# A change to a kernel

A Trainium2 kernel in Tile. Each change is traced through the code before it is run; then its result is given, and at the end why.

## The kernel

This version passes the check below. Parts that the changes do not touch are left out, as marked.

~~~python
from contextlib import ExitStack
import concourse.bass as bass
import concourse.tile as tile
from concourse import mybir
from concourse.bass import ds
from concourse.masks import make_identity
from concourse._compat import with_exitstack
F32 = mybir.dt.float32
I32 = mybir.dt.int32
AF = mybir.ActivationFunctionType
OP = mybir.AluOpType
AX = mybir.AxisListType
PSUM = bass.MemoryType.PSUM
DRAM = bass.MemoryType.DRAM
P = 128
EPS = 1e-5
OOB = 65536.0
def bcast_rows(ap, n):
    return bass.AP(tensor=ap.tensor, offset=ap.offset, ap=[[0, P], [1, n]])
@with_exitstack
def gnn_moe_kernel(ctx: ExitStack, tc: tile.TileContext, x, src, dst, wlT, b_l, wrT, gamma, beta,
                   wg1, bg1, wg2, bg2, w1, b1, g1T, be1T, w2, b2, g2T, be2T, w3, b3, out):
    nc = tc.nc
    N, D = x.shape
    NE = src.shape[0]
    E, _, H = w1.shape
    GH = wg1.shape[1]
    KD = D // P
    KH = H // P
    NT = -(-N // P)
    NP = NT * P
    BK = 32
    BL = -(-NE // (P * BK))
    NC = BK * BL
    TRASH = NP
    ROWS = TRASH + P
    W = D + 1
    KS = 18
    TG = P // KS
    NG = -(-NT // TG)
    LEN = NC + KS + 1
    assert D == 512 and H == 256 and N < OOB and ROWS < OOB and LEN * P < 1 << 24
    def rows(t):
        return min(P, N - t * P)
    const = ctx.enter_context(tc.tile_pool(name="const", bufs=1))
    dram = ctx.enter_context(tc.tile_pool(name="dram", bufs=1, space=DRAM))
    xn_d = dram.tile([NP, D], F32, name="xn_d")
    agg_d = dram.tile([ROWS, W], F32, name="agg_d")
    d_d = dram.tile([NP, D], F32, name="d_d")
    src_p = dram.tile([LEN, P], I32, name="src_p")
    dst_p = dram.tile([LEN, P], I32, name="dst_p")
    NQ = -(-NT // 7)
    ends = [-(-NT * q // NQ) for q in range(NQ + 1)]
    groups = [list(range(ends[q], ends[q + 1])) for q in range(NQ)]
    GMAX = max(len(g) for g in groups)
    SLOTS = (2 * N + E * (P - 1)) // P
    upto = [min(N, ends[q + 1] * P) for q in range(NQ)]
    done = [max(0, -(-(2 * n - E * (P - 1)) // P)) for n in upto[:-1]] + [SLOTS]
    RW = D + 16
    assert 1 + E <= RW - D
    xs_d = dram.tile([SLOTS + 1, P, RW], F32, name="xs_d")
    z_d = dram.tile([NT // 2, P, D], F32, name="z_d")
    identx = const.tile([P, P + 2], F32, name="identx")
    nc.vector.memset(identx[:, 0:1], 0.0)
    nc.vector.memset(identx[:, P + 1:], 0.0)
    ident = identx[:, 1:P + 1]
    make_identity(nc, ident)
    ones = const.tile([P, P], F32, name="ones")
    nc.vector.memset(ones, 1.0)
    mhalf = const.tile([P, KD], F32, name="mhalf")
    nc.vector.memset(mhalf, -0.5)
    mr = const.tile([P, NT, 2], F32, name="mr")
    nm = const.tile([P, NT], F32, name="nm")
    bn_a = const.tile([P, D], F32, name="bn_a")
    bn_b = const.tile([P, D], F32, name="bn_b")
    w1s = const.tile([P, KD, E, H], F32, name="w1s")
    w2s = const.tile([P, KH, E, H], F32, name="w2s")
    w3s = const.tile([P, KH, E, D], F32, name="w3s")
    b1s = const.tile([P, E, H], F32, name="b1s")
    b2s = const.tile([P, E, H], F32, name="b2s")
    b3s = const.tile([P, E, D], F32, name="b3s")
    gbe = const.tile([P, E, 4, KH], F32, name="gbe")
    wg1s = const.tile([P, KD, GH], F32, name="wg1s")
    bg1s = const.tile([GH, 1], F32, name="bg1s")
    wg2s = const.tile([GH + 1, E], F32, name="wg2s")
    order = const.tile([P, E], F32, name="order")
    expert = const.tile([P, E], F32, name="expert")
    slot = const.tile([P, SLOTS], F32, name="slot")
    tok = const.tile([P, NT], F32, name="tok")
    lower = const.tile([P, P], F32, name="lower")
    seg = const.tile([P, E, GMAX], F32, name="seg")
    seg2 = const.tile([P, 2, E], F32, name="seg2")
    isrow = const.tile([P, 2], F32, name="isrow")
    mr2 = const.tile([P, NT], F32, name="mr2")
    gts = [const.tile([GH + 1, P], F32, name=f"gts{i}") for i in range(2)]
    def route_numbers(pool):
        ints = []
        for f, pattern, base, mult in ((order, [[-1, E]], E, 0), (expert, [[1, E]], 0, 0),
                                       (slot, [[1, SLOTS]], 0, 0), (tok, [[P, NT]], 0, 1),
                                       (lower, [[1, P]], 0, -1)):
            i = pool.tile(list(f.shape), I32, name=f"ints{len(ints)}")
            nc.gpsimd.iota(i, pattern=pattern, base=base, channel_multiplier=mult)
            ints.append((f, i))
        def rest():
            for f, i in ints:
                nc.vector.tensor_copy(f, i)
            nc.vector.tensor_scalar(lower, lower, 0.0, None, op0=OP.is_gt)
            nc.vector.memset(seg, 1.0)
            nc.vector.memset(seg[:, :, 0:1], 0.0)
            nc.vector.memset(seg2, 1.0)
            nc.vector.memset(seg2[:, 1, 0:1], 0.0)
            nc.vector.tensor_scalar(isrow[:, 0:1], tok[:, NT - 1:NT], float(N), None, op0=OP.is_lt)
            nc.vector.tensor_scalar(isrow[:, 1:2], isrow[:, 0:1], -OOB, OOB, op0=OP.mult, op1=OP.add)
            nc.vector.tensor_scalar(mr2, mr[:, :, 1], 1.0, None, op0=OP.add)
            for g in gts:
                nc.vector.memset(g, 1.0)
        return rest
    with ExitStack() as gnn:
        big = gnn.enter_context(tc.tile_pool(name="big", bufs=1))
        edge = gnn.enter_context(tc.tile_pool(name="edge", bufs=1))
        first = ExitStack()
        prep = first.enter_context(tc.tile_pool(name="prep", bufs=1))
        work = first.enter_context(tc.tile_pool(name="rows", bufs=2))
        ps = gnn.enter_context(tc.tile_pool(name="ps", bufs=2, space=PSUM))
        fix = gnn.enter_context(tc.tile_pool(name="fix", bufs=1, space=PSUM))
        guard = tc.manual_schedule()
        guard.__enter__()
        wl = big.tile([P, KD, D], F32, name="wl")
        wr = big.tile([P, KD, D], F32, name="wr")
        gcol = big.tile([P, 3, KD], F32, name="gcol")
        shift = big.tile([P, D], F32, name="shift")
        sumd, sumq = bn_a, bn_b
        NU = -(-NT // 2)
        pairs = [list(range(2 * u, min(2 * u + 2, NT))) for u in range(NU)]
        X = {}
        def x_load(u):
            xt = work.tile([P, 2, D], F32, name="xt", bufs=6)
            n = sum(rows(t) for t in pairs[u])
            if n < P * len(pairs[u]):
                nc.vector.memset(xt[:, len(pairs[u]) - 1, :], 0.0)
            lo = pairs[u][0] * P
            if n >= P:
                k = n // P
                nc.sync.dma_start(xt[:, :k, :], x[lo:lo + k * P, :].rearrange("(j p) d -> p j d", p=P))
            if n % P:
                nc.sync.dma_start(xt[:n % P, n // P, :], x[lo + n // P * P:lo + n, :])
            X[u] = xt
        dst_i = prep.tile([P, NC], I32, name="dst_i")
        pad_i = prep.tile([P, 2, LEN - NC + P], I32, name="pad_i")
        full, tail = divmod(NE, NC)
        top = full // 32 * 32
        even = full // 16 * 16
        nc.vector.memset(dst_i[top:], int(OOB))
        nc.sync.dma_start(dst_i[:even], dst[:even * NC].rearrange("(p e) -> p e", e=NC))
        x_load(0)
        if even < full:
            nc.sync.dma_start(dst_i[even:full], dst[even * NC:full * NC].rearrange("(p e) -> p e", e=NC))
        if tail:
            nc.sync.dma_start(dst_i[full:full + 1, :tail], dst[full * NC:].rearrange("(o e) -> o e", o=1))
        nc.vector.memset(pad_i[:, 0, :], int(OOB))
        nc.vector.memset(pad_i[:, 1, :], 0)
        def copied(j, v, p):
            flat = p[:, :].rearrange("a b -> (a b)")
            n, m = divmod(NE, P)
            nc.sync.dma_start(flat[:n * P].rearrange("(a b) -> a b", b=n), v[:n * P].rearrange("(a b) -> a b", b=n))
            if m:
                nc.sync.dma_start(flat[n * P:NE].rearrange("(o e) -> o e", o=1), v[n * P:].rearrange("(o e) -> o e", o=1))
            n, m = divmod(LEN * P - NE, P)
            nc.sync.dma_start(flat[NE:NE + n * P].rearrange("(p e) -> p e", e=n), pad_i[:, j, :n])
            if m:
                nc.sync.dma_start(flat[NE + n * P:].rearrange("(o e) -> o e", o=1), pad_i[:1, j, :m])
        jrow_i = prep.tile([P, P], I32, name="jrow_i")
        jrow = edge.tile([P, P], F32, name="jrow")
        jrow_p = fix.tile([P, P], F32, name="jrow_p")
        nc.gpsimd.iota(jrow_i, pattern=[[1, P]], base=0, channel_multiplier=0)
        prow_i = prep.tile([P, 1], I32, name="prow_i")
        prow = edge.tile([P, 1], F32, name="prow")
        nc.gpsimd.iota(prow_i, pattern=[[0, 1]], base=0, channel_multiplier=1)
        tile_i = prep.tile([P, TG], I32, name="tile_i")
        nc.gpsimd.iota(tile_i, pattern=[[-KS, TG]], base=0, channel_multiplier=1)
        group_i = prep.tile([P, NG], I32, name="group_i")
        nc.gpsimd.iota(group_i, pattern=[[-TG, NG]], base=0, channel_multiplier=1)
        slot_i = prep.tile([P, TG, KS], I32, name="slot_i")
        nc.gpsimd.iota(slot_i, pattern=[[1, TG], [0, KS]], base=0, channel_multiplier=0)
        numbers = route_numbers(prep)
        NB = NG * TG + 1
        assert NB <= P
        nc.vector.tensor_copy(jrow, jrow_i)
        nc.vector.tensor_copy(jrow_p, jrow_i)
        nc.vector.tensor_copy(prow, prow_i)
        node = prep.tile([P, NB], F32, name="node")
        node_c = prep.tile([P, 1], F32, name="node_c")
        nc.vector.tensor_scalar(node, jrow[:, :NB], float(P), None, op0=OP.mult)
        nc.vector.tensor_scalar(node_c, prow, float(P), None, op0=OP.mult)
        def within(name, i, n, size):
            behind = prep.tile([P, n], F32, name=f"{name}_b")
            of = prep.tile([P, 2, n], F32, name=f"{name}_of")
            nc.vector.tensor_copy(behind, i)
            nc.vector.tensor_scalar(of[:, 0], behind, 0.0, None, op0=OP.is_ge)
            nc.vector.tensor_scalar(of[:, 1], behind, float(size), None, op0=OP.is_lt)
            nc.vector.tensor_mul(of[:, 0], of[:, 0], of[:, 1])
            nc.vector.tensor_mul(of[:, 1], of[:, 0], behind)
            left = prep.tile([P, 1], F32, name=f"{name}_l")
            nc.vector.tensor_reduce(left, of[:, 1], AX.X, OP.add)
            return of, left
        own, in_tile = within("own", tile_i, TG, KS)
        grp, in_group = within("grp", group_i, NG, TG)
        at_q = prep.tile([P, 2], F32, name="at_q")
        nc.vector.tensor_mul(own[:, 1], own[:, 0], jrow[:, :TG])
        nc.vector.tensor_reduce(at_q[:, 1:2], own[:, 1], AX.X, OP.add)
        nc.vector.tensor_copy(at_q[:, 0:1], in_tile)
        nc.vector.tensor_scalar(at_q, at_q, float(P), None, op0=OP.mult)
        off = prep.tile([P, NG], F32, name="off")
        nc.vector.tensor_scalar(off, jrow[:, :NG], float(TG * P), at_q[:, 1:2], op0=OP.mult, op1=OP.add)
        spread = prep.tile([P, P], F32, name="spread")
        nc.vector.memset(spread, 0.0)
        nc.vector.tensor_copy(spread[:, :TG * KS], slot_i.rearrange("p a b -> p (a b)"))
        nc.vector.tensor_scalar(spread[:, :TG * KS], spread[:, :TG * KS], in_group, None, op0=OP.is_equal)
        desc = prep.tile([P, 4], F32, name="desc")
        nc.vector.memset(desc, 0.0)
        samp = prep.tile([P, BK], F32, name="samp")
        cmp = prep.tile([P, NB, BK], F32, name="cmp")
        low = prep.tile([P, NB], F32, name="low")
        at_b = prep.tile([P, 1], F32, name="at_b")
        at_i = prep.tile([P, 1], I32, name="at_i")
        blk_i = prep.tile([P, BL], I32, name="blk_i")
        blk = prep.tile([P, BL], F32, name="blk")
        cnt = prep.tile([P, 1], F32, name="cnt")
        first_e = prep.tile([P, 1], F32, name="first_e")
        by_grp = prep.tile([P, NG], F32, name="by_grp")
        begin_i = prep.tile([P, NG], I32, name="begin_i")
        bad_i = edge.tile([P, 1], I32, name="bad_i")
        dcol = edge.tile([P, NG, P], F32, name="dcol")
        scol = edge.tile([P, NG, P], I32, name="scol")
        def sampled():
            nc.vector.tensor_copy(samp, dst_i.rearrange("p (b l) -> p b l", l=BL)[:, :, BL - 1])
            nc.vector.tensor_tensor(cmp, samp[:, None, :].to_broadcast([P, NB, BK]),
                                    node[:, :, None].to_broadcast([P, NB, BK]), op=OP.is_lt)
            nc.vector.tensor_reduce(low, cmp, AX.X, OP.add)
        def block_of():
            pb = ps.tile([P, 1], F32, name="pt")
            nc.tensor.matmul(pb[:NB], low, ones[:, 0:1], start=True, stop=True)
            nc.vector.tensor_scalar(at_b[:NB], pb[:NB], float(BL), None, op0=OP.mult)
            nc.vector.tensor_copy(at_i[:NB], at_b[:NB])
            nc.gpsimd.indirect_dma_start(
                out=blk_i[:NB], out_offset=None, in_=dst_p[:, :],
                in_offset=bass.IndirectOffsetOnAxis(ap=at_i[:NB, 0:1], axis=1))
        def first_of():
            nc.vector.tensor_copy(blk[:NB], blk_i[:NB])
            nc.vector.tensor_scalar(blk[:NB], blk[:NB], node_c[:NB], None, op0=OP.is_lt, op1=OP.add,
                                    accum_out=cnt[:NB])
            nc.vector.tensor_add(first_e[:NB], at_b[:NB], cnt[:NB])
            nc.vector.tensor_scalar(by_grp[:NB], grp[:NB, 0], first_e[:NB], None, op0=OP.mult)
            pb = ps.tile([P, NG], F32, name="pt")
            nc.tensor.matmul(pb, spread[:NB], by_grp[:NB], start=True, stop=True)
            nc.vector.tensor_scalar(by_grp, pb, at_q[:, 0:1], None, op0=OP.add)
            nc.vector.tensor_copy(begin_i, by_grp)
        SL = {}
        def slots_load(g):
            SL[g] = [prep.tile([P, P], I32, name=n, bufs=2) for n in ("sl_d", "sl_s")]
            for tl, p in zip(SL[g], (dst_p, src_p)):
                nc.gpsimd.indirect_dma_start(
                    out=tl, out_offset=None, in_=p[:, :],
                    in_offset=bass.IndirectOffsetOnAxis(ap=begin_i[:, g:g + 1], axis=1))
        def slots_turn(g):
            sl_d, sl_s = SL.pop(g)
            sf = prep.tile([P, 2, P], F32, name="sf", bufs=2)
            nc.vector.tensor_copy(sf[:, 0], sl_d)
            nc.vector.tensor_scalar(sf[:, 0], sf[:, 0], off[:, g:g + 1], None, op0=OP.subtract)
            nc.vector.tensor_copy(sf[:, 1], sl_s)
            pc = ps.tile([P, 2, P], F32, name="pt")
            for j in range(2):
                nc.tensor.transpose(pc[:, j], sf[:, j], ident)
            nc.vector.tensor_copy(dcol[:, g], pc[:, 0])
            nc.vector.tensor_copy(scol[:, g], pc[:, 1])
        def checked():
            less = cmp.rearrange("p a b -> p (a b)")
            nc.vector.scalar_tensor_tensor(less[:, :NC - 1], dst_i[:, :NC - 1], 0.0, dst_i[:, 1:],
                                           op0=OP.add, op1=OP.is_gt, accum_out=desc[:, 0:1])
            ends_ = prep.tile([P, 2], F32, name="ends_")
            nc.vector.tensor_copy(ends_[:, 0:1], dst_i[:, NC - 1:])
            nc.vector.tensor_copy(ends_[:, 1:2], dst_i[:, 0:1])
            pb = ps.tile([P, 2], F32, name="pt")
            nc.tensor.matmul(pb[:, 0:1], identx[:, 0:P], ends_[:, 0:1], start=True, stop=True)
            nc.tensor.matmul(pb[:NB - 1, 1:2], identx[:NB, 2:NB + 1], first_e[:NB], start=True, stop=True)
            nc.vector.tensor_tensor(desc[:, 1:2], pb[:, 0:1], ends_[:, 1:2], op=OP.is_gt)
            nc.vector.tensor_sub(cnt[:NB - 1], pb[:NB - 1, 1:2], first_e[:NB - 1])
            nc.vector.tensor_scalar(desc[:NB - 1, 2:3], cnt[:NB - 1], KS * P + 0.5, None, op0=OP.is_gt)
            nc.vector.tensor_reduce(desc[:, 3:4], desc[:, 0:3], AX.X, OP.add)
            pu = ps.tile([P, 1], F32, name="pt")
            nc.tensor.matmul(pu, ones, desc[:, 3:4], start=True, stop=True)
            nc.vector.tensor_scalar(bad_i, pu, 0.5, None, op0=OP.is_gt)
        NZ = NT // 2
        XT, Z = {}, {}
        def stats(u):
            for j, t in enumerate(pairs[u]):
                st = work.tile([P, 6], F32, name="st", bufs=4)
                nc.vector.bn_stats(st, X[u][:, j, :])
                nc.vector.bn_aggr(mr[:, t, :], st)
            v = mr[:, pairs[u][0]:pairs[u][-1] + 1, 1]
            nc.vector.tensor_scalar(v, v, EPS, None, op0=OP.add)
            nc.gpsimd.tensor_tensor(v, v, mhalf[:, :len(pairs[u])], op=OP.pow)
        def normed_rows(u):
            lo, hi = pairs[u][0], pairs[u][-1] + 1
            nc.vector.scalar_tensor_tensor(nm[:, lo:hi], mr[:, lo:hi, 0], -1.0, mr[:, lo:hi, 1],
                                           op0=OP.mult, op1=OP.mult)
            for j, t in enumerate(pairs[u]):
                nc.scalar.activation(X[u][:, j, :], X[u][:, j, :], AF.Identity, bias=nm[:, t:t + 1],
                                     scale=mr[:, t, 1:2])
        def rows_store(u):
            lo, n = pairs[u][0] * P, len(pairs[u])
            nc.sync.dma_start(xn_d[lo:lo + n * P, :].rearrange("(j p) d -> p j d", p=P), X[u][:, :n, :])
        def turned(work, rows_):
            pt = ps.tile([P, KD, P], F32, name="pt")
            for k in range(KD):
                nc.tensor.transpose(pt[:, k, :], rows_[:, k * P:(k + 1) * P], ident)
            xT = work.tile([P, KD, P], F32, name="xT")
            nc.scalar.copy(xT, pt)
            return xT
        def product(p, xT, w, start, stop, part=range(KD)):
            for k in part:
                nc.tensor.matmul(p, xT[:, k, :], w[:, k, :], start=start and k == 0, stop=stop and k == KD - 1)
        def shift_of(xT):
            pz = ps.tile([P, D], F32, name="ph")
            product(pz, xT, wr, True, False)
            product(pz, xT, wl, False, True)
            near = work.tile([P, D], F32, name="near", bufs=1)
            nc.scalar.copy(near, pz)
            pm = ps.tile([P, D], F32, name="pa")
            nc.tensor.matmul(pm, ones, near, start=True, stop=True)
            nc.scalar.mul(shift, pm, 1.0 / P)
        def z_of(u):
            xT = XT.pop(u)
            if u == 0:
                shift_of(xT)
            Z[u] = ps.tile([P, D], F32, name="ph")
            product(Z[u], xT, wr, True, True)
        def z_store(u):
            zt = work.tile([P, D], F32, name="zt")
            nc.vector.tensor_sub(zt, Z.pop(u), shift)
            nc.sync.dma_start(z_d[u], zt)
        nc.sync.dma_start(wr, wrT.rearrange("(k p) o -> p k o", p=P))
        x_load(1)
        copied(0, dst, dst_p)
        nc.sync.dma_start(wl, wlT.rearrange("(k p) o -> p k o", p=P))
        x_load(2)
        copied(1, src, src_p)
        x_load(3)
        steps = {3: sampled, 4: block_of, 6: first_of, NU: checked, NU + 1: numbers}
        steps.update({8 + g: (lambda g=g: slots_load(g)) for g in range(NG)})
        turns = {10 + g: g for g in range(NG)}
        for u in range(NU + 3):
            if u and u + 3 < NU:
                x_load(u + 3)
            if 0 <= u - 2 < NZ:
                z_of(u - 2)
            if 0 <= u - 1 < NU:
                normed_rows(u - 1)
            if u < NU:
                stats(u)
            if u in steps:
                steps[u]()
            if u in turns:
                slots_turn(turns[u])
            if 0 <= u - 1 < NZ:
                XT[u - 1] = turned(work, X[u - 1][:, 0, :])
            if 0 <= u - 3 < NZ:
                z_store(u - 3)
            if 0 <= u - 1 < NU:
                rows_store(u - 1)
            if u == 0:
                nc.vector.memset(sumd, 0.0)
                nc.vector.memset(sumq, 0.0)
        first.close()
        second = ExitStack()
        work = second.enter_context(tc.tile_pool(name="chunks", bufs=2))
        def mean_of(cnt):
            rc = work.tile([P, 2], F32, name="rc")
            nc.vector.tensor_scalar(rc[:, 0:1], cnt, 1.0, None, op0=OP.max)
            nc.vector.reciprocal(rc[:, 1:2], rc[:, 0:1])
            return rc[:, 1:2]
        def early(t):
            return t % 2 == 0 and t // 2 < NZ
        def own_load(work, t):
            a = work.tile([P, D], F32, name="xo", bufs=4)
            nc.sync.dma_start(a, z_d[t // 2] if early(t) else xn_d[t * P:(t + 1) * P, :])
            return a
        def summed(work, t, ph, z):
            r = rows(t)
            dt = work.tile([P, D], F32, name="dt", bufs=3)
            if early(t):
                nc.vector.tensor_add(dt, ph, z)
            else:
                nc.vector.tensor_sub(dt, ph, shift)
            sq = fix.tile([P, D], F32, name="sq")
            nc.scalar.activation(sq, dt, AF.Square)
            nc.vector.tensor_add(sumd[:r], sumd[:r], dt[:r])
            nc.vector.tensor_add(sumq[:r], sumq[:r], sq[:r])
            nc.sync.dma_start(d_d[t * P:(t + 1) * P, :], dt)
        later = [lambda i=i, v=v: nc.sync.dma_start(gcol[:, i, :], v.rearrange("(k p) -> p k", p=P))
                 for i, v in enumerate((gamma, beta, b_l))]
        later += [lambda: nc.sync.dma_start(wg1s, wg1.rearrange("(k p) g -> p k g", p=P)),
                  lambda: nc.sync.dma_start(bg1s, bg1.rearrange("(p o) -> p o", o=1)),
                  lambda: nc.sync.dma_start(wg2s[:GH], wg2),
                  lambda: nc.sync.dma_start(wg2s[GH:], bg2.rearrange("(o p) -> o p", o=1))]
        later += [lambda j=j, a=a: nc.sync.dma_start(gbe[:, :, j, :], a.rearrange("p (e k) -> p e k", k=KH))
                  for j, a in enumerate((g1T, be1T, g2T, be2T))]
        later += [lambda k=k: nc.sync.dma_start(w1s[:, k], w1[:, k * P:(k + 1) * P, :].rearrange("e p h -> p e h"))
                  for k in range(KD)]
        later += [lambda k=k: nc.sync.dma_start(w2s[:, k], w2[:, k * P:(k + 1) * P, :].rearrange("e p h -> p e h"))
                  for k in range(KH)]
        later += [lambda k=k: nc.sync.dma_start(w3s[:, k], w3[:, k * P:(k + 1) * P, :].rearrange("e p o -> p e o"))
                  for k in range(KH)]
        later += [lambda b=b, a=a: nc.sync.dma_start(b.rearrange("p e h -> p (e h)"),
                                                     bcast_rows(a, b.shape[1] * b.shape[2]))
                  for b, a in ((b1s, b1), (b2s, b2), (b3s, b3.rearrange("e o -> (e o)")))]
        n_later = len(later)
        SEL, OWN, PH, PA, RC = {}, {}, {}, {}, {}
        def selected(t):
            SEL[t] = work.tile([P, KS, P], F32, name="sel")
            nc.vector.tensor_tensor(SEL[t], jrow_p[:, None, :].to_broadcast([P, KS, P]),
                                    dcol[:, t // TG, (t % TG) * KS:(t % TG + 1) * KS, None].to_broadcast([P, KS, P]),
                                    op=OP.is_equal)
        def counted_edges(t):
            ss = work.tile([P, P], F32, name="ss")
            nc.vector.tensor_reduce(ss, SEL[t].rearrange("p k j -> p j k"), AX.X, OP.add)
            return ss
        def mean_turned(t):
            ag = work.tile([P, D], F32, name="ag", bufs=1)
            nc.scalar.activation(ag, PA.pop(t), AF.Copy, scale=RC.pop(t))
            PA[t] = turned(work, ag)
        def mean_product(t, k):
            if early(t) and k == 0:
                PH[t] = ps.tile([P, D], F32, name="ph")
            product(PH[t], PA[t], wl, early(t), True, [k])
        def own_product(t, k):
            if k == 0:
                PH[t] = ps.tile([P, D], F32, name="ph")
            product(PH[t], OWN[t], wr, True, False, [k])
        def between(t, k):
            if t and k == 2:
                mean_turned(t - 1)
            if k == 3:
                pc = ps.tile([P, 1], F32, name="pt")
                nc.tensor.matmul(pc, ss, ones[:, 0:1], start=True, stop=True)
                RC[t] = mean_of(pc)
                if t + 1 < NT:
                    selected(t + 1)
            if t and k in (5, 7, 9, 11):
                mean_product(t - 1, (k - 5) // 2)
            if t and k == 12:
                summed(work, t - 1, PH.pop(t - 1), OWN.pop(t - 1))
                PA.pop(t - 1)
            if t + 1 < NT and not early(t + 1):
                if k == 12:
                    OWN[t + 1] = turned(work, OWN[t + 1])
                if 14 <= k < 14 + KD:
                    own_product(t + 1, k - 14)
            if k == 13 and t + 3 < NT:
                OWN[t + 3] = own_load(work, t + 3)
            if k == 13:
                while later and len(later) * (NT - 4) > (NT - 5 - t) * n_later:
                    with nc.allow_non_contiguous_dma(reason="a feature to a partition"):
                        later.pop(0)()
        assert KS == 18 and KD == 4
        selected(0)
        for t in range(min(3, NT)):
            OWN[t] = own_load(work, t)
        for t in range(NT):
            ss = counted_edges(t)
            PA[t] = ps.tile([P, D], F32, name="pa")
            for k in range(KS):
                xg = work.tile([P, D], F32, name="xg", bufs=10)
                c = (t % TG) * KS + k
                nc.gpsimd.indirect_dma_start(
                    out=xg, out_offset=None, in_=xn_d[:, :],
                    in_offset=bass.IndirectOffsetOnAxis(ap=scol[:, t // TG, c:c + 1], axis=0))
                nc.tensor.matmul(PA[t], SEL[t][:, k, :], xg, start=(k == 0), stop=(k == KS - 1))
                between(t, k)
            SEL.pop(t)
        mean_turned(NT - 1)
        for k in range(KD):
            mean_product(NT - 1, k)
        summed(work, NT - 1, PH.pop(NT - 1), OWN.pop(NT - 1))
        guard.__exit__(None, None, None)
        second.close()
        second = ExitStack()
        work = second.enter_context(tc.tile_pool(name="other", bufs=2))
        flag = nc.values_load(bad_i[0:1, 0:1], skip_runtime_bounds_check_because="it is 0 or 1")
        with tc.If(flag > 0):
            zero = work.tile([P, D], F32, name="zero", bufs=1)
# ... lines 492 to 495 left out
            before = work.tile([P, P], F32, name="before", bufs=1)
            trash = work.tile([P, 1], F32, name="trash", bufs=1)
            trash_i = work.tile([P, 1], I32, name="trash_i", bufs=1)
# ... lines 499 to 501 left out
            with tc.For_i(0, NC, 1) as i:
                dc = work.tile([P, 1], F32, name="fdc", bufs=1)
                di = work.tile([P, 1], I32, name="fdi", bufs=1)
                sc = work.tile([P, 1], I32, name="fsc", bufs=1)
                with nc.allow_non_contiguous_dma(reason="an edge to a partition"):
                    nc.sync.dma_start(di, dst_p[ds(i, 1), :].rearrange("o p -> p o"))
                    nc.sync.dma_start(sc, src_p[ds(i, 1), :].rearrange("o p -> p o"))
                nc.vector.tensor_copy(dc, di)
                xg = work.tile([P, D], F32, name="xg")
# ... lines 511 to 513 left out
                pd = ps.tile([P, P], F32, name="pt")
                nc.tensor.transpose(pd, dc.to_broadcast([P, P]), ident)
                res = work.tile([P, W], F32, name="res", bufs=1)
                pa = ps.tile([P, D], F32, name="pa")
                m = work.tile([P, P], F32, name="m", bufs=1)
                nc.vector.tensor_scalar(m, pd, dc, None, op0=OP.is_equal, op1=OP.add, accum_out=res[:, D:])
                earlier = work.tile([P, 2], F32, name="earlier", bufs=1)
                mb = work.tile([P, P], F32, name="mb", bufs=1)
                nc.vector.scalar_tensor_tensor(mb, m, 1.0, before, op0=OP.mult, op1=OP.mult,
                                               accum_out=earlier[:, 0:1])
                nc.tensor.matmul(pa, m, xg, start=True, stop=True)
                nc.scalar.copy(res[:, :D], pa)
                fx = work.tile([P, 3], F32, name="fx", bufs=1)
                fi = work.tile([P, 1], I32, name="fi", bufs=1)
# ... lines 528 to 538 left out
            for t in range(NT):
                at = work.tile([P, W], F32, name="at")
# ... lines 541 to 543 left out
                ph = ps.tile([P, D], F32, name="ph")
                if not early(t):
                    product(ph, turned(work, z), wr, True, False)
                product(ph, turned(work, at[:, :D]), wl, early(t), True)
                summed(work, t, ph, z)
        second.close()
        work = gnn.enter_context(tc.tile_pool(name="nodes", bufs=1))
        sums = ps.tile([P, 2, KD], F32, name="pt")
        for i, s in enumerate((sumd, sumq)):
            for k in range(KD):
                nc.tensor.matmul(sums[:, i, k:k + 1], s[:, k * P:(k + 1) * P], ones[:, 0:1],
                                 start=True, stop=True)
        mom = work.tile([P, 4, KD], F32, name="mom")
        mean, var, ta, tb = (mom[:, i] for i in range(4))
# ... lines 558 to 567 left out
        for v, bn in ((ta, bn_a), (tb, bn_b)):
            pr = ps.tile([P, KD, P], F32, name="pa")
# ... lines 570 to 572 left out
    wts = ctx.enter_context(tc.tile_pool(name="wts", bufs=1))
    sb = ctx.enter_context(tc.tile_pool(name="sb", bufs=2))
    ps = ctx.enter_context(tc.tile_pool(name="ps2", bufs=1, space=PSUM))
    t2s = []
    for i in range(2):
        t2s.append(wts.tile([P, GMAX, RW], F32, name=f"t2{i}"))
    state = wts.tile([P, 2, E], F32, name="state0")
    total = wts.tile([P, 2], F32, name="total0")
    nc.vector.memset(state, 0.0)
    nc.vector.memset(total, 0.0)
    listed = wts.tile([P, 2, SLOTS], F32, name="listed")
    nc.vector.memset(listed[:, 0], float(SLOTS))
    nc.vector.memset(listed[:, 1], 0.0)
    def no_tokens(a):
        nc.vector.memset(a, 0.0)
        nc.vector.memset(a[:, D:D + 1], OOB)
        return a
    JOBS = {}
    class Step:
        def __init__(self):
            self.mv = sb.tile([P, 3, 3], F32, name="mv", bufs=6)
            self.used = []
        def stats(self, row, a):
            st = sb.tile([P, 6], F32, name=f"st{row}", bufs=3)
            nc.vector.bn_stats(st, a)
            nc.vector.bn_aggr(self.mv[:, row, 0:2], st)
            self.used.append(row)
            return self.mv[:, row, 1:2], self.mv[:, row, 2:3]
        def scales(self):
            if self.used:
                lo, hi = min(self.used), max(self.used) + 1
                assert hi - lo == len(self.used)
                self.part = self.mv[:, lo:hi]
                nc.vector.tensor_scalar(self.part[:, :, 1], self.part[:, :, 1], EPS, None, op0=OP.add)
                nc.gpsimd.tensor_tensor(self.part[:, :, 1], self.part[:, :, 1], mhalf[:, :hi - lo], op=OP.pow)
        def shifts(self):
            if self.used:
                nc.vector.scalar_tensor_tensor(self.part[:, :, 2], self.part[:, :, 0], -1.0,
                                               self.part[:, :, 1], op0=OP.mult, op1=OP.mult)
                self.used = []
    def normed(out_, in_, scale_shift):
        nc.scalar.activation(out_, in_, AF.Identity, bias=scale_shift[1], scale=scale_shift[0])
    tokens, PL = {}, {}
    def token_load(q, j):
        t = groups[q][j]
        r = rows(t)
        xt = sb.tile([P, D], F32, name="xt", bufs=5)
        dt = sb.tile([P, D], F32, name="dt", bufs=3)
        if r < P:
            nc.vector.memset(xt, 0.0)
        nc.sync.dma_start(xt[:r], x[t * P:t * P + r, :])
        nc.sync.dma_start(dt, d_d[t * P:(t + 1) * P, :])
        tokens[q, j] = xt, dt
    def token_scale(q, j):
        dt = tokens[q, j][1]
        nc.vector.tensor_mul(dt, dt, bn_a)
        nc.vector.tensor_add(dt, dt, bn_b)
    def token_shift(q, j):
        t = groups[q][j]
        xt = tokens[q, j][0]
        nc.scalar.activation(xt, xt, AF.Identity, bias=nm[:, t:t + 1], scale=mr2[:, t:t + 1])
    def token_sum(q, j, step):
        t = groups[q][j]
        r = rows(t)
        xt, dt = tokens[q, j]
        nc.vector.scalar_tensor_tensor(xt, dt, 0.0, xt, op0=OP.max, op1=OP.add)
        w = nc.sync.dma_start(out[t * P:t * P + r, :], xt[:r])
        tc.declare_no_dep(w.ins, group="added", reason="rows that no expert has seen yet")
        tokens[q, j] = xt, step.stats(0, xt)
    def token_norm(q, j):
        xt, ss = tokens[q, j]
        normed(t2s[q % 2][:, j, :D], xt, ss)
    def token_turn(q, j):
        pt = ps.tile([P, KD, P], F32, name="pt", bufs=3)
        for k in range(KD):
            nc.tensor.transpose(pt[:, k, :], t2s[q % 2][:, j, k * P:(k + 1) * P], ident)
        tt = sb.tile([P, KD, P], F32, name="tt")
        nc.scalar.copy(tt, pt)
        tokens[q, j] = tt
    def token_gate(q, j):
        tt = tokens.pop((q, j))
        pg = ps.tile([GH, P], F32, name="pg")
        for k in range(KD):
            nc.tensor.matmul(pg, wg1s[:, k, :], tt[:, k, :], start=(k == 0), stop=(k == KD - 1))
        g = gts[j % 2]
        nc.scalar.activation(g[:GH], pg, AF.Gelu, bias=bg1s)
        tokens[q, j] = g
    def token_logits(q, j):
        g = tokens.pop((q, j))
        if j == 0:
            PL[q] = ps.tile([P, GMAX, E], F32, name="pl")
        nc.tensor.matmul(PL[q][:, j, :], g, wg2s, start=True, stop=True)
    def row_scatter(at, rows_):
        st = nc.gpsimd.indirect_dma_start(
            out=xs_d.rearrange("n p c -> (n p) c"), out_offset=bass.IndirectOffsetOnAxis(ap=at, axis=0),
            in_=rows_, in_offset=None, bounds_check=SLOTS * P - 1, oob_is_err=False)
        tc.declare_no_dep(st.ins, group="rows", reason="every row is written once")
        tc.declare_no_dep(st.ins, group="full", reason="a full tile gets no more rows")
        tc.add_to_no_dep_group("rows", st.ins)
    ROUTE = {}
    def route(q):
# ... lines 674 to 679 left out
        def small(name):
            return sb.tile([P, GMAX, E], F32, name=name, bufs=1)[:, :n]
        a, o, m, ahead = small("ga"), small("go"), small("gm"), small("gp")
        mm = sb.tile([P, 2, GMAX, E], F32, name="gmm", bufs=1)[:, :, :n]
        am = sb.tile([P, 2, GMAX, E], F32, name="gam", bufs=1)[:, :, :n]
        s = sb.tile([P, 4, GMAX], F32, name="gs", bufs=1)[:, :, :n]
        cw = t2[:, :n, D + 1:D + 1 + E]
        def wide(v):
            return v[:, :, None].to_broadcast([P, n, E])
        def each(v, k=n):
            return v[:, None, :].to_broadcast([P, k, E])
# ... lines 691 to 708 left out
        pr = ps.tile([P, 2, GMAX, E], F32, name="pl")
        nc.tensor.matmul(pr[:, 0, :n], lower, m, start=True, stop=True)
        nc.tensor.matmul(pr[:, 1, :n], ones, m, start=True, stop=True)
        yield
        nc.vector.tensor_add(s[:, 0], s[:, 2], s[:, 3])
# ... lines 714 to 718 left out
        tot = sb.tile([P, E, GMAX], F32, name="tot", bufs=1)
        inc = sb.tile([P, E, GMAX], F32, name="inc", bufs=1)
# ... lines 721 to 727 left out
        f = sb.tile([P, 10, E], F32, name="rf", bufs=1)
        f_i = sb.tile([P, 2, E], I32, name="rf_i", bufs=1)
# ... lines 730 to 738 left out
        new_state = wts.tile([P, 2, E], F32, name=f"state{(q + 1) % 2}")
        new_total = wts.tile([P, 2], F32, name=f"total{(q + 1) % 2}")
        nc.vector.scalar_tensor_tensor(new_state[:, 0], tiles[:, 1], -float(P), rowsum, op0=OP.mult, op1=OP.add)
        kinds = sb.tile([P, 2, E], F32, name="kinds", bufs=1)
        incl = sb.tile([P, 2, E], F32, name="incl", bufs=1)
        excl = sb.tile([P, 2, E], F32, name="excl", bufs=1)
# ... lines 745 to 763 left out
        nc.vector.scalar_tensor_tensor(o, a, float(P), o, op0=OP.mult, op1=OP.add)
        pos = sb.tile([P, 2, GMAX], I32, name="pos")
        pf = sb.tile([P, 2, GMAX], F32, name="pf", bufs=1)
# ... lines 767 to 776 left out
        KM = max((min(SLOTS, 2 * upto[i] // P) if i < NQ - 1 else SLOTS) - (done[i - 1] if i else 0) for i in range(NQ))
        h1 = sb.tile([P, KM, E], F32, name="h1", bufs=1)[:, :k]
        h2 = sb.tile([P, KM, E], F32, name="h2", bufs=1)[:, :k]
        v = sb.tile([P, 3, KM], F32, name="hv", bufs=1)[:, :, :k]
# ... lines 781 to 802 left out
        jobs = wts.tile([P, 2, m], I32, name=f"jobs{q}")
# ... lines 804 to 811 left out
        if last:
            free = sb.tile([P, 3, E], F32, name="free", bufs=1)
            free_i = wts.tile([P, E], I32, name="free_i")
# ... lines 815 to 823 left out
    def send(q, j):
        for i in range(2):
            row_scatter(ROUTE[q][:, i, j:j + 1], t2s[q % 2][:, j, :])
    XE, EV, XT, HN, HT, OE = {}, {}, {}, {}, {}, {}
    PE_, DVE_, ACT_, SP_ = (mybir.EngineType.PE, mybir.EngineType.DVE, mybir.EngineType.Activation,
                            mybir.EngineType.SP)
    def job_load(p):
        sl, e = JOBS[p]
        at = nc.values_load(sl, engines=[SP_], min_val=0, max_val=SLOTS,
                            skip_runtime_bounds_check_because="a tile's number, or SLOTS")
        xe = sb.tile([P, RW], F32, name="xe", bufs=4)
        ld = nc.sync.dma_start(xe, xs_d[ds(at, 1)].rearrange("o p c -> p (o c)"))
        tc.add_to_no_dep_group("full", ld.ins)
        XE[p] = xe
    def job_turn(p):
        xe = XE.pop(p)
        e = nc.values_load(JOBS[p][1], engines=[PE_, DVE_, ACT_], min_val=0, max_val=E - 1,
                           skip_runtime_bounds_check_because="an expert's number")
        to = sb.tile([P, 1], I32, name="to", bufs=14)
        cw = sb.tile([P, 1], F32, name="cw", bufs=14)
# ... lines 844 to 846 left out
        pt = ps.tile([P, KD, P], F32, name="pt", bufs=3)
        for k in range(KD):
            nc.tensor.transpose(pt[:, k, :], xe[:, k * P:(k + 1) * P], ident)
        XT[p] = sb.tile([P, KD, P], F32, name="xT")
        nc.scalar.copy(XT[p], pt)
    def layer(p, i, step):
        e = EV[p][0]
        lhs, w, b, kk = (XT, w1s, b1s, KD) if i == 0 else (HT, w2s, b2s, KH)
        lhs = lhs.pop(p)
        pm = ps.tile([P, H], F32, name="pm", bufs=2)
        for k in range(kk):
            nc.tensor.matmul(pm, lhs[:, k, :], w[:, k, ds(e, 1), :].rearrange("p o h -> p (o h)"),
                             start=(k == 0), stop=(k == kk - 1))
        hn = sb.tile([P, H], F32, name=f"hn{i}", bufs=3)
        nc.vector.tensor_add(hn, pm, b[:, ds(e, 1), :].rearrange("p o h -> p (o h)"))
        HN[p] = hn, step.stats(1 + i, hn)
    def layer_norm(p):
        hn, ss = HN[p]
        normed(hn, hn, ss)
    def layer_turn(p, i):
        e = EV[p][0]
        hn, _ = HN.pop(p)
        hT = sb.tile([P, KH, P], F32, name=f"hT{i}")
        pt = ps.tile([P, KD, P], F32, name="pt", bufs=3)
        for k in range(KH):
            nc.tensor.transpose(pt[:, k, :], hn[:, k * P:(k + 1) * P], ident)
        for k in range(KH):
            gb = gbe[:, ds(e, 1), :, k].rearrange("p o j -> p (o j)")
            nc.scalar.activation(hT[:, k, :], pt[:, k, :], AF.Gelu,
                                 bias=gb[:, 2 * i + 1:2 * i + 2], scale=gb[:, 2 * i:2 * i + 1])
        HT[p] = hT
    def job_product(p):
        e = EV[p][0]
        hT = HT.pop(p)
        po = ps.tile([P, D], F32, name="po")
        for k in range(KH):
            nc.tensor.matmul(po, hT[:, k, :], w3s[:, k, ds(e, 1), :].rearrange("p o h -> p (o h)"),
                             start=(k == 0), stop=(k == KH - 1))
        OE[p] = po
    def job_bias(p):
        e = EV[p][0]
        oe = sb.tile([P, D], F32, name="oe", bufs=3)
        nc.vector.tensor_add(oe, OE[p], b3s[:, ds(e, 1), :].rearrange("p o h -> p (o h)"))
        OE[p] = oe
    def job_weigh(p):
        nc.scalar.mul(OE[p], OE[p], EV[p][2])
    def job_out(p):
        _, to, _ = EV.pop(p)
        st = nc.gpsimd.indirect_dma_start(
            out=out[:, :], out_offset=bass.IndirectOffsetOnAxis(ap=to[:, 0:1], axis=0),
            in_=OE.pop(p), in_offset=None, bounds_check=N - 1, oob_is_err=False, compute_op=OP.add)
        tc.add_to_no_dep_group("added", st.ins)
    flat = [(q, j) for q in range(NQ) for j in range(len(groups[q]))]
    seq, LAGS = [], 8
    let_in = 0
    tprev = Step()
    def at(lag):
        return seq[-1 - lag] if lag < len(seq) else None
    def enter():
        n = sum(a is not None for a in seq)
        seq.append(flat[n] if n < let_in else None)
    def move():
        nonlocal tprev
# ... lines 910 to 930 left out
    def loads(n):
        nonlocal loaded
        while loaded < min(n, SLOTS) and next(q for q in range(NQ) if loaded < done[q]) in sent:
            job_load(loaded)
            loaded += 1
    def run(s, prev, moves=False, do=(), late=()):
        def on(lag):
            return 0 <= s - lag < SLOTS
# ... lines 939 to 985 left out
    W = {}
    def begin(q):
        W[q] = route(q)
    def part(q):
        return next(W[q], "end") != "end"
    def listed_all(q):
        while part(q):
            pass
        sent.add(q)
    MATH = 7
    def let(q):
        nonlocal let_in
        let_in = sum(len(g) for g in groups[:q + 1])
    with tc.manual_schedule():
# ... lines 1000 to 1008 left out
        for i in range(n0):
# ... lines 1010 to 1012 left out
            if i == 3:
                listed_all(0)
                no = sb.tile([P, RW], F32, name="xe", bufs=4)
# ... lines 1016 to 1032 left out
                def put(where, i, f, *args):
                    where[min(i, n - 1)].append(lambda: f(*args))
# ... lines 1035 to 1057 left out
def kernel(**inputs):
# ... lines 1059 to 1062 left out
    E, H = a["L0_ffn_g1"].shape
    def columns(v):
        return v.reshape(E * H // P, P).T
    g, f = "L0_gnn_", "L0_ffn_"
    args = {
        "x": a["x"], "src": a["src"], "dst": a["dst"],
        "wlT": a[g + "W_l"].T, "b_l": a[g + "b_l"], "wrT": a[g + "W_r"].T,
        "gamma": a[g + "gamma"], "beta": a[g + "beta"],
# ... lines 1071 to 1076 left out
    }
    nc = bacc.Bacc("TRN2", target_bir_lowering=False, num_devices=1)
    arrays, aps = {}, []
    for name, v in args.items():
        v = np.ascontiguousarray(v)
        arrays[f"in_{name}"] = v
        aps.append(nc.dram_tensor(f"in_{name}", v.shape, mybir.dt.from_np(v.dtype), kind="ExternalInput").ap())
    aps.append(nc.dram_tensor("out_0", a["x"].shape, F32, kind="ExternalOutput").ap())
# ... lines 1085 to 1089 left out
~~~

## The check

Each version is built for the chip and then run in the instruction-level simulator with its race detector on. The run must end, and the outputs must be finite and agree with the reference within bounds. A version can fail by a data race, a semaphore race, a deadlock, NaN or inf, wrong values, a read of memory that it has not written, or a refusal by the build. The simulator fills memory that was never written with NaN and refuses most reads of bytes that still belong to an earlier tile. Tile gives a tile its slot at its first write; tiles of one tag take their slots in the order in which the code first writes them, while other ready work may be reordered; a deadlock over slots is found when the kernel is built.

## Change 1, to the kernel above

~~~diff
--- before.py
+++ after.py
@@ -162,13 +162,13 @@
         def copied(j, v, p):
             flat = p[:, :].rearrange("a b -> (a b)")
             n, m = divmod(NE, P)
-            nc.sync.dma_start(flat[:n * P].rearrange("(a b) -> a b", b=n), v[:n * P].rearrange("(a b) -> a b", b=n))
+            nc.scalar.dma_start(flat[:n * P].rearrange("(a b) -> a b", b=n), v[:n * P].rearrange("(a b) -> a b", b=n))
             if m:
-                nc.sync.dma_start(flat[n * P:NE].rearrange("(o e) -> o e", o=1), v[n * P:].rearrange("(o e) -> o e", o=1))
+                nc.scalar.dma_start(flat[n * P:NE].rearrange("(o e) -> o e", o=1), v[n * P:].rearrange("(o e) -> o e", o=1))
             n, m = divmod(LEN * P - NE, P)
-            nc.sync.dma_start(flat[NE:NE + n * P].rearrange("(p e) -> p e", e=n), pad_i[:, j, :n])
+            nc.scalar.dma_start(flat[NE:NE + n * P].rearrange("(p e) -> p e", e=n), pad_i[:, j, :n])
             if m:
-                nc.sync.dma_start(flat[NE + n * P:].rearrange("(o e) -> o e", o=1), pad_i[:1, j, :m])
+                nc.scalar.dma_start(flat[NE + n * P:].rearrange("(o e) -> o e", o=1), pad_i[:1, j, :m])
         jrow_i = prep.tile([P, P], I32, name="jrow_i")
         jrow = edge.tile([P, P], F32, name="jrow")
         jrow_p = fix.tile([P, P], F32, name="jrow_p")
@@ -310,50 +310,50 @@
         def rows_store(u):
             lo, n = pairs[u][0] * P, len(pairs[u])
             nc.sync.dma_start(xn_d[lo:lo + n * P, :].rearrange("(j p) d -> p j d", p=P), X[u][:, :n, :])
-        def turned(work, rows_):
+        def turned(work, rows_, bufs=2):
             pt = ps.tile([P, KD, P], F32, name="pt")
             for k in range(KD):
                 nc.tensor.transpose(pt[:, k, :], rows_[:, k * P:(k + 1) * P], ident)
-            xT = work.tile([P, KD, P], F32, name="xT")
+            xT = work.tile([P, KD, P], F32, name="xT", bufs=bufs)
             nc.scalar.copy(xT, pt)
             return xT
         def product(p, xT, w, start, stop, part=range(KD)):
             for k in part:
                 nc.tensor.matmul(p, xT[:, k, :], w[:, k, :], start=start and k == 0, stop=stop and k == KD - 1)
-        def shift_of(xT):
+        near = prep.tile([P, D], F32, name="near")
+        def shift_near():
             pz = ps.tile([P, D], F32, name="ph")
-            product(pz, xT, wr, True, False)
-            product(pz, xT, wl, False, True)
-            near = work.tile([P, D], F32, name="near", bufs=1)
+            product(pz, XT[0], wr, True, False)
+            product(pz, XT[0], wl, False, True)
             nc.scalar.copy(near, pz)
+        def shift_of():
             pm = ps.tile([P, D], F32, name="pa")
             nc.tensor.matmul(pm, ones, near, start=True, stop=True)
             nc.scalar.mul(shift, pm, 1.0 / P)
         def z_of(u):
-            xT = XT.pop(u)
-            if u == 0:
-                shift_of(xT)
             Z[u] = ps.tile([P, D], F32, name="ph")
-            product(Z[u], xT, wr, True, True)
+            product(Z[u], XT.pop(u), wr, True, True)
         def z_store(u):
-            zt = work.tile([P, D], F32, name="zt")
+            zt = w3s[:, 0, u % 4, :]
             nc.vector.tensor_sub(zt, Z.pop(u), shift)
             nc.sync.dma_start(z_d[u], zt)
+        copied(0, dst, dst_p)
         nc.sync.dma_start(wr, wrT.rearrange("(k p) o -> p k o", p=P))
         x_load(1)
-        copied(0, dst, dst_p)
+        x_load(2)
         nc.sync.dma_start(wl, wlT.rearrange("(k p) o -> p k o", p=P))
-        x_load(2)
+        x_load(3)
         copied(1, src, src_p)
-        x_load(3)
-        steps = {3: sampled, 4: block_of, 6: first_of, NU: checked, NU + 1: numbers}
+        steps = {3: sampled, 4: block_of, 6: first_of, NU - 4: checked, NU: numbers}
         steps.update({8 + g: (lambda g=g: slots_load(g)) for g in range(NG)})
         turns = {10 + g: g for g in range(NG)}
-        for u in range(NU + 3):
+        for u in range(NU + 4):
             if u and u + 3 < NU:
                 x_load(u + 3)
-            if 0 <= u - 2 < NZ:
-                z_of(u - 2)
+            if u == 3:
+                shift_of()
+            if 0 <= u - 3 < NZ:
+                z_of(u - 3)
             if 0 <= u - 1 < NU:
                 normed_rows(u - 1)
             if u < NU:
@@ -363,9 +363,11 @@
             if u in turns:
                 slots_turn(turns[u])
             if 0 <= u - 1 < NZ:
-                XT[u - 1] = turned(work, X[u - 1][:, 0, :])
-            if 0 <= u - 3 < NZ:
-                z_store(u - 3)
+                XT[u - 1] = turned(work, X[u - 1][:, 0, :], 4)
+            if u == 2:
+                shift_near()
+            if 0 <= u - 4 < NZ:
+                z_store(u - 4)
             if 0 <= u - 1 < NU:
                 rows_store(u - 1)
             if u == 0:
~~~

### Trace

1. The diff, hunk by hunk.
   - `copied`: its four DMAs move from `nc.sync` to `nc.scalar`; they touch `dst_p`, `src_p` and `pad_i`.
   - `turned`: a `bufs` parameter for tag `xT`, 4 in the first loop.
   - `shift_of` is split. `shift_near` uses tag `ph` and a `near` now in `prep`; `shift_of` uses tag `pa`.
   - `z_of`: the shift call leaves.
   - `z_store`: `zt` becomes `w3s[:, 0, u % 4, :]`.
   - The preload order changes; `checked` moves to NU-4 and `numbers` to NU.
   - The loop runs NU+4 trips; `z_of` lags by 3, `z_store` by 4.

2. DMAs on the scalar queue. Is the operand form legal there? The copies are plain int32, DRAM to DRAM and SBUF to DRAM, with no cast and no accumulate. The Trainium skill's DMA page states that ACT-issued DMAs are HWDGE and that such plain transfers belong there. The source `pad_i` is filled by two vector memsets printed before the definition of `copied`, hence before both calls. The ACT queue therefore waits for VectorE, which waits on nothing from ACT at that point.

3. Order to the readers of `dst_p` and `src_p`. The skill's DMA page says that issuing engines share the 16 DMA engines and that only a completion semaphore orders two DMAs. The readers are `block_of` (u=4) and `slots_load` (u=8+g), issued from GpSimd. Both arrays are tiles of the `dram` pool, so the dependency is tracked and a wait is generated whatever engine issues the write. Both calls of `copied` stand before the loop, so the write is traced before the read. Closed.

4. `near` and `shift`. Who writes `XT[0]` before `shift_near`? At u=1 `XT[0] = turned(work, X[0]...)`; at u=2 `XT[1]` is made, then `shift_near()` reads `XT[0]` without popping it. At u=3 `shift_of()` reads `near` and writes `shift`, then `z_of(0)` pops `XT[0]`. At u=4 `z_store(0)` first reads `shift`. `wl` and `wr` are loaded before the loop. Each name has its writer first. `near` is a one-buffer `prep` tile written once, and `prep` stays open until `first.close()` after the loop.

5. Tag `xT`, 4 slots. At trip u, `z_of(u-3)` precedes `turned(u-1)`. u=1: XT0. u=2: XT1. u=3: XT0 consumed, XT2 written. u=4: XT1 consumed, XT3. u=5: XT2 consumed, XT4 reuses XT0's slot, whose readers (`shift_near`, `z_of(0)`) are already issued. At most three are live, so no slot wait can point forward.

6. Tag `ph`, 2 PSUM slots. pz takes slot 0 at u=2 and is released by `nc.scalar.copy(near, pz)` in the same call. Z0 takes slot 1 at u=3. Z1 takes slot 0 at u=4, before `z_store(0)`. Z2 at u=5 needs slot 1, whose reader `z_store(0)` was issued at u=4. Middle trip u=20: Z17 is written while Z16 still lives, and Z15's store was at u=19. Two are live, and two exist. The tags remain pt, ph, pa at two each plus `jrow_p` and `sq`: 8 banks, as before. `pa` is used once here.

7. Last trips. `z_store` reaches index NZ-1 at u = NZ+3. With NT odd, NZ = NU-1 and this is NU+2; with NT even it is NU+3, and `range(NU + 4)` includes it. `z_of(NZ-1)` falls at NZ+2. All `z_d` rows that `own_load` reads for early tiles are written.

8. `w3s` as staging. Could expert weights be overwritten, or staging bytes remain in them? The only printed load of `w3s` is in `later`, whose closures are popped in `between`, traced after this loop. Each w3 load writes the whole `w3s[:, k]`, covering the four staging rows of k=0. The tile's access history makes it wait for the last `z_store` DMA, and makes a `tensor_sub` at u+4 wait for the DMA of u. Each row is `[P, D]`, 512 fp32, matching `Z` and `shift`. The index u % 4 reaches 3, so E must be at least 4; E is not printed, though `RW` leaves room for up to 15 experts. This is a residual risk, not a finding. VectorE here has one PSUM and one SBUF input, which is legal.

9. Moved steps. `checked` at NU-4 needs `dst_i`, `first_e` (u=6) and `cmp`, `cnt` free (last used at u=3 and u=6). Does key NU-4 collide with `8 + g`, since `steps.update` would overwrite it and leave `bad_i` unwritten? The keys reach 7+NG, with NG = ceil(NT/7). The sizes are not printed. The edge budget KS*P = 2304 per tile and NB ≤ 128 suit graphs of dozens of tiles; NT=79, for example, gives NU=40, NG=12, keys 8 to 19 against 36. A collision needs NT at about 32 or fewer. For the sizes that suggests it is clear, though not proved.

10. `numbers` at NU reads `mr[:, :, 1]` into `mr2`. The last write is the GpSimd pow in `stats(NU-1)` at trip NU-1, and the GpSimd result is waited for through the tile dependency. `normed_rows(NU-1)` at trip NU only reads `mr`. The integer tiles live in `prep`, still open.

11. Load order on the sync queue. x_load(0..3) stay first in tag order, and 6 `xt` buffers hold. Load 6 at u=3 reuses X0, whose last read is `rows_store(0)` at u=1. No wait points forward.

12. Space. In the first phase `zt` gives back 2 × 2 KiB, `xT` takes 2 × 2 KiB more, and `near` moves from `work` to `prep` at the same 2 KiB. The net is zero, so no sum is needed.

13. Weighing. No fault is established. The riskiest new access is the staging in `w3s`, closed by the tracked history of that tile and by the later full loads `nc.sync.dma_start(w3s[:, k], ...)`. The residual risks are the unseen E and NT. The forecast is that the version passes.

Verdict before the run: it passes the check (chance of passing: 88 in 100).

### Result

The version passed the check.

## Why change 1 passed

A near version read memory that it had not written, or went out of bounds:

~~~text
RuntimeError: Attempt to read data for sbuf tensor mr_78 (id: 9) accessed memory that's partially uninitialized
~~~

From that version to this one:

~~~diff
--- before.py
+++ after.py
@@ -345,5 +345,5 @@
         x_load(3)
         copied(1, src, src_p)
-        steps = {3: sampled, 4: block_of, 6: first_of, NU - 4: checked, NU - 3: numbers}
+        steps = {3: sampled, 4: block_of, 6: first_of, NU - 4: checked, NU: numbers}
         steps.update({8 + g: (lambda g=g: slots_load(g)) for g in range(NG)})
         turns = {10 + g: g for g in range(NG)}
~~~

The easiest place to break was the moved `numbers` step. Its `rest()` runs `nc.vector.tensor_scalar(mr2, mr[:, :, 1], 1.0, None, op0=OP.add)`, which reads the variance column of every tile in `mr`. Those columns are filled one pair per trip: `stats(u)` runs under `if u < NU`, writes `mr[:, t, :]` with `bn_aggr`, then adds `EPS` and takes the power on GpSimd. The last pair is written at trip NU-1.

With `NU: numbers` the step runs at trip NU, after all pairs. In the near version `NU - 3: numbers` runs at trip NU-3, after that trip's `stats`, because `if u in steps` stands below `if u < NU`. Pairs NU-2 and NU-1 are then still unwritten, and the run stopped with `mr_78` "partially uninitialized". The rule comes from the code and the check: Tile orders a read behind writes traced before it, and cannot order it behind writes traced later, so the place of the call decides.

The other new lags hold in the code: `near` is written at u=2 and read at u=3, `shift` is written at u=3 and first read at u=4, and `z_of(u-3)` frees an `xT` slot before the next is taken.

On a chip. No chip run of this version is shown, and a pass in the simulator leaves that open.

The trace in hindsight. The forecast was right. Step 10 decided it: it places the last write of `mr` at trip NU-1 and the read at trip NU, and the near version's message names that same tile. Step 13 nevertheless ranked the `w3s` staging as the riskiest access; the known failure lies in the `mr` read instead. Step 3 is incomplete in "The readers are `block_of` (u=4) and `slots_load` (u=8+g)": the branch under `tc.If(flag > 0)` also reads `dst_p` and `src_p`, through `nc.sync`. That branch is traced later, so the step's conclusion stands. Steps 8 and 9 rested on guesses about E and NT, which are not printed; the pass shows that neither the index `u % 4` nor the key NU-4 broke this run's sizes.

To carry over. When a step that reads a whole statistics tile is moved to another trip of an unrolled loop, find the trip that writes the tile's last column and check that the read is traced after it.
